# A change to a kernel

A Trainium2 kernel in Tile for eight cores. Each change is traced through the code before it is run; then its result is given, and at the end why.

## The inputs

From the reference program:

~~~python
kernel_name = 'mk_seq_preln_d1_jaxref_r8_46ca5b'
~~~

The reference program's inputs, by name, type and shape, before any split over the cores:

~~~text
L0_attn_x: bfloat16 [8, 512, 128]
L0_attn_Wk: bfloat16 [128, 128]
L0_attn_bk: bfloat16 [128]
L0_attn_Wv: bfloat16 [128, 512]
L0_attn_bv: bfloat16 [512]
L0_attn_Wf: bfloat16 [512, 128]
L0_attn_bf: bfloat16 [128]
L0_ffn_w_q: bfloat16 [128, 512]
L0_ffn_w_k: bfloat16 [128, 512]
L0_ffn_w_gate: bfloat16 [128, 64]
L0_ffn_value_experts: bfloat16 [8, 8, 128, 64]
L0_ffn_output_experts: bfloat16 [8, 8, 64, 128]
~~~

## The kernel

This version passes the check below.

~~~python
from concourse import mybir
F32 = mybir.dt.float32
BF = mybir.dt.bfloat16
HF = mybir.dt.float16
ALU = mybir.AluOpType
ACT = mybir.ActivationFunctionType
AX = mybir.AxisListType
def input_shard_spec():
    return {"L0_attn_x": (("core_a", "core_b", "hbm"), None, None)}
class Plan:
    HOP = 0.19
    def __init__(self, slots):
        self.busy = {e: [] for e in "ADG"}
        self.pe = 0.0
        self.work = {}
        self.slots = {k: [0.0] * n for k, n in slots.items()}
        self.ev = {}
        self.streams = []
    def when(self, *names):
        return max((self.ev.get(n, INF) for n in names), default=0.0)
    def peek(self, eng, cost, after):
        t = after
        for a, b in self.busy[eng]:
            if t + cost <= a:
                break
            t = max(t, b)
        return t
    def op(self, eng, cost, after):
        t = self.peek(eng, cost, after)
        self.busy[eng].append((t, t + cost))
        self.busy[eng].sort()
        return t + cost + self.HOP
    def chain(self, after, *ops):
        for eng, cost in ops:
            after = self.op(eng, cost, after)
        return after
    def rush(self, after, *ops):
        for eng, cost in ops:
            self.op(eng, cost, after)
            after += 0.25 + cost + self.HOP
        return after
    def best(self, after, lean=0.0, **cost):
        e = min(cost, key=lambda e: self.peek(e, cost[e], after) + cost[e] - (lean if e == "G" else 0.0))
        return e, self.op(e, cost[e], after)
    def take(self, tag):
        self.slots[tag].remove(min(self.slots[tag]))
    def give(self, tag, t):
        self.slots[tag].append(t)
    def add(self, prio, gen):
        self.streams.append([prio, gen, next(gen)])
    def start_of(self, req):
        t = max(req[0]() if callable(req[0]) else req[0], self.pe)
        need = {}
        for tag in req[2]:
            need[tag] = need.get(tag, 0) + 1
        for tag, n in need.items():
            have = sorted(self.slots[tag])
            t = max(t, have[n - 1] if len(have) >= n else INF)
        return t
    def run_pe(self, t, cost):
        while cost > 1e-9:
            w = int((t + 8.7) // 3.413)
            slow = 1.6 if w > 4 and self.work.get(w - 1, 0.0) < 1.57 else 1.0
            part = min(cost, ((w + 1) * 3.413 - 8.7 - t) / slow + 1e-6)
            self.work[w] = self.work.get(w, 0.0) + part
            t += part * slow
            cost -= part
        return t
    def run(self):
        while self.streams:
            at = [(self.start_of(x[2]), x[0]() if callable(x[0]) else x[0], i) for i, x in enumerate(self.streams)]
            first = min(at)[0]
            assert first < INF, "no stream can go on"
            t, _, i = min((a for a in at if a[0] <= first + 0.03), key=lambda a: a[1])
            x = self.streams[i]
            for tag in x[2][2]:
                self.take(tag)
            self.pe = self.run_pe(t, x[2][1])
            try:
                x[2] = x[1].send(self.pe + self.HOP)
            except StopIteration:
                del self.streams[i]
INF = float("inf")
PRIO = {
    "pre": [3.15, 3.6, 2.51, 2.64],
    "scores1": 0.63,
    "values1": 1.12,
    "post1": [-0.3, -0.3, -0.3, -0.3],
    "qk2": [2.59, -1.0, 1.48, 3.08],
    "values2": [0.3, 0.58, 0.51, 1.51],
    "scores2": [1.11, 3.61, 0.58, 1.72],
    "attend2": [2.26, 1.21, -0.94, -0.13],
    "out2": [1.87, 2.75, 1.35, -0.5],
}
START = [0.0, 5, 6.78, 11.0]
GELU = {1: [0, 1], 2: [2], 3: [3]}
RS_MIN, RS_MAX = 1e-30, 1e25
def kernel(tc, ins, outs):
    nc = tc.nc
    out = outs[0]
    x_d = ins["L0_attn_x"]
    NT = 4
    gdram = [nc.dram_tensor(f"gate_rows{t}", [64, 128], BF) for t in range(NT)]
    from contextlib import ExitStack
    with ExitStack() as es:
        cst = es.enter_context(tc.sbuf_pool(name="cst", bufs=1))
        per = es.enter_context(tc.sbuf_pool(name="per", bufs=1))
        gp = es.enter_context(tc.sbuf_pool(name="gp", bufs=3))
        g1p = es.enter_context(tc.sbuf_pool(name="g1p", bufs=1))
        wk = es.enter_context(tc.sbuf_pool(name="wk", bufs=2))
        pp = es.enter_context(tc.sbuf_pool(name="pp", bufs=8))
        p2p = es.enter_context(tc.sbuf_pool(name="p2p", bufs=10))
        yp = es.enter_context(tc.sbuf_pool(name="yp", bufs=3))
        ps_sc = es.enter_context(tc.psum_pool(name="ps_sc", bufs=2))
        ps_py = es.enter_context(tc.psum_pool(name="ps_py", bufs=3))
        ps_a1 = es.enter_context(tc.psum_pool(name="ps_a1", bufs=3))
        warm_in = cst.tile([128, 512], BF, name="warm_in")
        nc.gpsimd.memset(warm_in[:].bitcast(F32), 0.0)
        def warm(n):
            wt = ps_sc.tile([128, 512], F32, name="warm", tag="sc")
            for _ in range(n):
                nc.tensor.matmul(wt[:], warm_in[:, 0:128], warm_in[:], start=True, stop=True)
        xb = cst.tile([128, NT, 128], BF, name="xb")
        nc.sync.dma_start(out=xb[:, 0, :], in_=x_d[0, 0:128, :])
        nc.sync.dma_start(out=xb[:, 1:NT, :], in_=x_d[0, 128:512, :].rearrange("(t p) d -> p t d", p=128))
        Wk = cst.tile([128, 128], BF, name="Wk")
        nc.scalar.dma_start(out=Wk[:], in_=ins["L0_attn_Wk"][:, :])
        Wv = cst.tile([128, 512], BF, name="Wv")
        nc.sync.dma_start(out=Wv[:], in_=ins["L0_attn_Wv"][:, :])
        bias = cst.tile([128, 768], BF, name="bias")
        nc.gpsimd.memset(bias[:], 0.0)
        nc.scalar.dma_start(out=bias[0:1, 0:128], in_=ins["L0_attn_bk"][:].unsqueeze(0))
        nc.scalar.dma_start(out=bias[0:1, 128:640], in_=ins["L0_attn_bv"][:].unsqueeze(0))
        nc.scalar.dma_start(out=bias[0:1, 640:768], in_=ins["L0_attn_bf"][:].unsqueeze(0))
        e0 = cst.tile([128, 128], BF, name="e0")
        nc.vector.memset(e0[:], 0.0)
        nc.vector.memset(e0[0:1, :], 1.0)
        Wf = cst.tile([128, 4, 128], BF, name="Wf")
        Wf32 = cst.tile([128, 4, 128], F32, name="Wf32")
        Wg = cst.tile([128, 64], BF, name="Wg")
        nc.sync.dma_start(out=Wg[:], in_=ins["L0_ffn_w_gate"][:, :])
        nc.sync.dma_start(out=Wf[:], in_=ins["L0_attn_Wf"][:, :].rearrange("(c p) d -> p c d", p=128))
        Wq2 = cst.tile([128, 512], BF, name="Wq2")
        nc.sync.dma_start(out=Wq2[:], in_=ins["L0_ffn_w_q"][:, :])
        Wk2 = cst.tile([128, 512], BF, name="Wk2")
        nc.sync.dma_start(out=Wk2[:], in_=ins["L0_ffn_w_k"][:, :])
        VE = cst.tile([128, 8, 8, 64], BF, name="VE")
        for e in range(8):
            nc.sync.dma_start(out=VE[:, :, e, :], in_=ins["L0_ffn_value_experts"][e, :, :, :].rearrange("h d k -> d h k"))
        OE = cst.tile([128, 4, 8, 128], BF, name="OE")
        for h in range(8):
            nc.sync.dma_start(
                out=OE[64 * (h % 2) : 64 * (h % 2) + 64, h // 2, :, :],
                in_=ins["L0_ffn_output_experts"][:, h, :, :].rearrange("e k d -> k e d"),
            )
        ones_f = cst.tile([128, 128], F32, name="ones_f")
        nc.vector.memset(ones_f[:], 1.0)
        id_f = cst.tile([128, 128], F32, name="id_f")
        nc.gpsimd.affine_select(
            out=id_f[:], in_=ones_f[:], pattern=[[-1, 128]], compare_op=ALU.is_equal, fill=0.0, base=0, channel_multiplier=1
        )
        id_h = cst.tile([128, 128], HF, name="id_h")
        nc.vector.tensor_copy(id_h[:], id_f[:])
        id_b = cst.tile([128, 128], BF, name="id_b")
        nc.vector.tensor_copy(id_b[:], id_f[:])
        neg4 = cst.tile([128, 4, 128], BF, name="neg4")
        nc.vector.memset(neg4[:].rearrange("p a q -> p (a q)"), 0.0)
        nc.gpsimd.affine_select(
            out=neg4[:], in_=neg4[:], pattern=[[0, 4], [1, 128]], compare_op=ALU.is_ge, fill=-1e30, base=0, channel_multiplier=-1
        )
        mhalf = cst.tile([128, NT], F32, name="mhalf")
        nc.vector.memset(mhalf[:], -0.5)
        QM = [per.tile([128, 4, 4, 128], HF, name=f"QM{t}") for t in range(NT)]
        qM2 = [per.tile([128, 4, 2, 128], BF, name=f"qM2_{t}") for t in range(NT)]
        zero = cst.tile([128, 256], F32, name="zero")
        nc.vector.memset(zero[:], 0.0)
        nc.vector.memset(QM[0][:].rearrange("p s j q -> p (s j q)").bitcast(F32), 0.0)
        for t in (1, 3):
            nc.scalar.copy(
                QM[t][:].rearrange("p s j q -> p (s j q)").bitcast(F32).rearrange("p (a b) -> p a b", a=4),
                zero[:].unsqueeze(1).to_broadcast([128, 4, 256]),
            )
        KT = per.tile([128, NT, 4, 128], HF, name='KT')
        Qx = [per.tile([128, 16, 4, 8], HF, name=f"Qx{t}") for t in range(NT)]
        Kx = [per.tile([128, 16, 4, 8], HF, name=f"Kx{t}") for t in range(NT)]
        Vh = [per.tile([128, 16, 33], BF, name=f"Vh{t}") for t in range(NT)]
        Vl = [per.tile([128, 16, 32], BF, name=f"Vl{t}") for t in range(NT)]
        V2 = [per.tile([128, 8, 65], BF, name=f"V2_{t}") for t in range(NT)]
        def pads(t):
            nc.gpsimd.memset(Qx[t][:, :, 3, :], 0.0)
            nc.gpsimd.memset(Kx[t][:, :, 3, :], 0.0)
            nc.gpsimd.memset(Vh[t][:, :, 32:33], 1.0)
            nc.gpsimd.memset(V2[t][:, :, 64:65], 1.0)
        kT2 = [per.tile([128, 4, 128], BF, name=f"kT2_{t}") for t in range(NT)]
        x2T_ = [per.tile([128, 2, 128], HF, name=f"x2T{t}") for t in range(NT)]
        gm_ = [per.tile([128, 8, 8], BF, name=f"gm{t}") for t in range(NT)]
        gmB = [None] * NT
        xx1 = [per.tile([128, 128], F32, name=f"xx1_{t}") for t in range(NT)]
        xn = [per.tile([128, 128], F32, name=f"xn{t}") for t in range(NT)]
        own = [per.tile([128, 128], BF, name=f"own{t}") for t in range(NT)]
        every = [per.tile([128, 8, 128], BF, name=f"every{t}") for t in range(NT)]
        late = {}
        def rstd_of(var, n, tag):
            ve = wk.tile([128, n], F32, name=f"ve_{tag}", tag=f"ve_{tag}")
            nc.vector.tensor_scalar(ve[:], var, 1e-5, None, op0=ALU.add)
            r = wk.tile([128, n], F32, name=f"r_{tag}", tag=f"r_{tag}")
            late["r23"] = nc.gpsimd.tensor_tensor(r[:], ve[:], mhalf[:, 0:n], op=ALU.pow)
            return r
        o1 = per.tile([128, NT, 16, 32], F32, name="o1")
        o2 = [per.tile([128, 8, 64], BF, name=f"o2_{t}") for t in range(NT)]
        RS = per.tile([128, NT, 24], F32, name="RS")
        mv1 = per.tile([128, NT, 2], F32, name="mv1")
        SLOTS = {"sc": 2, "a1": 3, "py": 3, "p": 8, "p2": 10}
        pl = Plan(SLOTS)
        safe = False
        def copier(e):
            return {"A": nc.scalar.copy, "D": nc.vector.tensor_copy}[e]
        def mm(n):
            return max(n / 1.95, 25) / 1000 + 0.003
        def ln1(ts):
            for t in ts:
                st = wk.tile([128, 6], F32, name="st", tag="st")
                nc.vector.bn_stats(st[:], xb[:, t, :])
                nc.vector.bn_aggr(mv1[:, t, :], st[:])
            return rstd_of(mv1[:, ts[0] : ts[-1] + 1, 1], len(ts), f"ln1{ts[0]}")
        def prologue(t, r1, t0):
            yield t0, 0.0, []
            pads(t)
            x1 = wk.tile([128, 128], F32, name="x1", tag="x1")
            if t == 1:
                with tc.issue_after(late["kt", 0].ins):
                    nc.vector.tensor_scalar(x1[:], xb[:, t, :], mv1[:, t, 0:1], r1, op0=ALU.subtract, op1=ALU.mult)
            else:
                nc.vector.tensor_scalar(x1[:], xb[:, t, :], mv1[:, t, 0:1], r1, op0=ALU.subtract, op1=ALU.mult)
            qx = Qx[t][:]
            xs = wk.tile([128, 2, 128], HF, name="xs", tag="xs")
            nc.vector.tensor_copy(xs[:, 0, :], x1[:])
            nc.vector.tensor_tensor(xs[:, 1, :], x1[:], xs[:, 0, :], op=ALU.subtract)
            xhv = xs[:, 0, :].rearrange("p (h d) -> p h d", d=8)
            if t:
                pl.op("G", 0.38, t0 + 0.5)
            cp = nc.vector.tensor_copy if t == 0 else nc.gpsimd.tensor_copy
            cp(qx[:, :, 0:2, :], xhv.unsqueeze(2).to_broadcast([128, 16, 2, 8]))
            cp(qx[:, :, 2, :], xs[:, 1, :].rearrange("p (h d) -> p h d", d=8))
            nc.gpsimd.tensor_tensor(xx1[t][:], x1[:], xb[:, t, :], op=ALU.add)
            if t == 0:
                tc.no_sync_barrier()
            tx = pl.chain(t0, ("D", 0.6))
            tq = pl.chain(tx, ("D", 0.23) if t == 0 else ("G", 0.57))
            e = yield tx, 2 * mm(128), ["py"]
            pt = ps_py.tile([128, 2, 128], HF, name="pt", tag="py")
            nc.tensor.transpose(pt[:, 0, :], xs[:, 0, :], id_h[:])
            nc.tensor.transpose(pt[:, 1, :], xs[:, 1, :], id_h[:])
            x1T = wk.tile([128, 2, 128], HF, name="x1T", tag="x1T")
            who, tT = pl.best(e, A=0.264, D=0.2)
            copier(who)(x1T[:], pt[:])
            pl.give("py", tT)
            e = yield max(tq, 0), 4 * mm(128), ["py"]
            qs = qx.rearrange("p (s j) a d -> p s (j a d)", s=4)
            pq = ps_py.tile([128, 4, 128], HF, name="pq", tag="py")
            for s in range(4):
                nc.tensor.transpose(pq[:, s, :], qs[:, s, :], id_h[:])
            if t < 2:
                d = e
                for j in range(4):
                    who, tj = pl.best(e, A=0.478, D=0.331)
                    copier(who)(QM[t][32 * j : 32 * j + 32, :, j, :], pq[32 * j : 32 * j + 32, :, :])
                    d = max(d, tj)
                pl.give("py", d)
                pl.ev["QM", t] = d
            else:
                QT = wk.tile([128, 4, 128], HF, name="QT", tag="QT")
                who, d = pl.best(e, A=0.478, D=0.331)
                copier(who)(QT[:], pq[:])
                pl.give("py", d)
                for j in range(4):
                    nc.sync.dma_start(out=QM[t][32 * j : 32 * j + 32, :, j, :], in_=QT[32 * j : 32 * j + 32, :, :])
                pl.ev["QM", t] = d + 3.0
            e = yield tT, 3 * mm(128), ["py"]
            pk = ps_py.tile([128, 128], F32, name="pk", tag="py")
            nc.tensor.matmul(pk[:], x1T[:, 0, :], Wk[:], start=True, stop=False)
            nc.tensor.matmul(pk[:], x1T[:, 1, :], Wk[:], start=False, stop=False)
            nc.tensor.matmul(pk[:], e0[:], bias[:, 0:128], start=False, stop=True)
            kx = Kx[t][:]
            pkv = pk[:].rearrange("p (h d) -> p h d", d=8)
            nc.vector.tensor_copy(kx[:, :, 0:4:2, :], pkv.unsqueeze(2).to_broadcast([128, 16, 2, 8]))
            late["kx", t] = nc.vector.tensor_tensor(kx[:, :, 1, :], pkv, kx[:, :, 0, :], op=ALU.subtract)
            tk = pl.chain(e, ("D", 0.56))
            pl.give("py", tk)
            pl.ev["kx", t] = tk
            if t == 0:
                warm(5)
            e = yield tk, 4 * mm(128), ["py"]
            ks = kx.rearrange("p (s j) a d -> p s (j a d)", s=4)
            pk2 = ps_py.tile([128, 4, 128], HF, name="pk2", tag="py")
            for s in range(4):
                nc.tensor.transpose(pk2[:, s, :], ks[:, s, :], id_h[:])
            who, d = pl.best(e, A=0.478, D=0.331) if t else ("D", pl.op("D", 0.331, e))
            late["kt", t] = copier(who)(KT[:, t, :, :], pk2[:])
            pl.give("py", d)
            pl.ev["KT", t] = d
            e = yield tT, 3 * mm(512), ["py"]
            pv = ps_py.tile([128, 512], F32, name="pv", tag="py")
            nc.tensor.matmul(pv[:], x1T[:, 0, :], Wv[:], start=True, stop=False)
            nc.tensor.matmul(pv[:], x1T[:, 1, :], Wv[:], start=False, stop=False)
            nc.tensor.matmul(pv[:], e0[:], bias[:, 128:640], start=False, stop=True)
            pvv = pv[:].rearrange("p (h d) -> p h d", d=32)
            nc.scalar.copy(Vh[t][:, :, 0:32], pvv)
            nc.vector.tensor_tensor(Vl[t][:], pvv, Vh[t][:, :, 0:32], op=ALU.subtract)
            d = pl.chain(e, ("A", 0.478), ("D", 0.602))
            pl.give("py", d)
            pl.ev["V", t] = d
        units = []
        for t in range(NT):
            for u in range(2):
                for kb in [t] + list(range(t)):
                    for ss in range(2):
                        units.append((t, u, kb, ss))
        P = {}
        def scores1():
            for n, (t, u, kb, ss) in enumerate(units):
                e = yield (lambda t=t, kb=kb: pl.when(("QM", t), ("KT", kb))), mm(512) * (1 + (kb == t)), ["sc", "p"]
                s_ = 2 * u + ss
                sc = ps_sc.tile([128, 4, 128], F32, name="sc", tag="sc")
                nc.tensor.matmul(sc[:], KT[:, kb, s_, :], QM[t][:, s_, :, :], start=True, stop=kb != t)
                if kb == t:
                    nc.tensor.matmul(sc[:], id_b[:], neg4[:], start=False, stop=True)
                p = pp.tile([128, 4, 128], F32, name="p", tag="p")
                nc.scalar.activation(p[:], sc[:], ACT.Exp)
                x = pl.op("A", 0.478, e)
                pl.give("sc", x)
                hi = p[:].bitcast(BF).rearrange("p h (q two) -> p h q two", two=2)[:, :, :, 1]
                lo = pp.tile([128, 4, 128], BF, name="lo", tag="lo")
                who, d = pl.best(x, D=0.602, G=1.217, lean=0.5)
                (nc.gpsimd if who == "G" else nc.vector).tensor_tensor(lo[:], p[:], hi, op=ALU.subtract)
                P[n] = (hi, lo)
                pl.ev["lo", n] = d
        def values1():
            acc = None
            for n, (t, u, kb, ss) in enumerate(units):
                first = kb == t and ss == 0
                lastkb = kb == (t - 1 if t else 0)
                e = yield (lambda n=n, kb=kb: pl.when(("lo", n), ("V", kb))), 12 * 0.028, ["a1"] if first else []
                hi, lo = P.pop(n)
                if first:
                    acc = ps_a1.tile([128, 8, 33], F32, name="acc", tag="a1")
                for j in range(4):
                    h = 8 * u + 4 * ss + j
                    a = 4 * ss + j
                    nc.tensor.matmul(acc[:, a, :], hi[:, j, :], Vh[kb][:, h, :], start=first and j == 0, stop=False, skip_group_check=True)
                    nc.tensor.matmul(acc[:, a, 0:32], hi[:, j, :], Vl[kb][:, h, :], start=False, stop=False, skip_group_check=True)
                for j in range(4):
                    h = 8 * u + 4 * ss + j
                    a = 4 * ss + j
                    nc.tensor.matmul(acc[:, a, :], lo[:, j, :], Vh[kb][:, h, :], start=False, stop=lastkb, skip_group_check=True)
                pl.give("p", e)
                if lastkb and ss == 1:
                    rs = RS[:, t, 8 * u : 8 * u + 8]
                    nc.vector.reciprocal(rs, acc[:, :, 32])
                    nc.vector.tensor_tensor(
                        o1[:, t, 8 * u : 8 * u + 8, :], acc[:, :, 0:32], rs.unsqueeze(2).to_broadcast([128, 8, 32]), op=ALU.mult
                    )
                    d = pl.chain(e, ("D", 0.45))
                    pl.give("a1", d)
                    if u == 1:
                        pl.ev["o1", t] = d
                        if t in last_of:
                            start_post(last_of[t])
        last_of = GELU
        def start_post(ts):
            n = len(ts)
            g = g1p.tile([128, n, 4, 128], F32, name="g", tag=f"g{n}")
            nc.scalar.activation(
                g[:].rearrange("p t c n -> p (t c n)"), o1[:, ts[0] : ts[-1] + 1, :, :].rearrange("p t h d -> p (t h d)"), ACT.Gelu
            )
            d = pl.op("A", 1.283 + 0.5 * n + 1.283, pl.when(*[("o1", t) for t in ts])) - 1.283
            for i, t in enumerate(ts):
                pl.add(PRIO["post1"][t], post1(t, g[:, i, :, :], d))
        wf_ready = []
        def post1(t, g, t0):
            if not wf_ready:
                wf_ready.append(late["r23"])
                with tc.issue_after(wf_ready[0].ins):
                    nc.gpsimd.tensor_copy(Wf32[:], Wf[:])
            if not safe:
                with tc.issue_after(wf_ready[0].ins):
                    nc.gpsimd.memset(qM2[t][:].rearrange("p c j q -> p (c j q)").bitcast(F32), 0.0)
            e = yield t0, 4 * 0.135, ["py"]
            with tc.high_priority():
                pg = ps_py.tile([128, 4, 128], F32, name="pg", tag="py")
                for c in range(4):
                    nc.tensor.transpose(pg[:, c, :], g[:, c, :], id_f[:])
                gT = wk.tile([128, 4, 128], F32, name="gT", tag="gT")
                who, d = pl.best(e, A=0.478, D=0.598)
                copier(who)(gT[:], pg[:])
                pl.give("py", d)
            e = yield d, 1.0, ["py"]
            with tc.high_priority():
                pw = ps_py.tile([128, 128], F32, name="pw", tag="py")
                nc.tensor.matmul(pw[:], e0[:], bias[:, 640:768], start=True, stop=False)
                for c in range(4):
                    nc.tensor.matmul(pw[:], gT[:, c, :], Wf32[:, c, :], start=False, stop=c == 3)
                nc.vector.tensor_tensor(xn[t][:], pw[:], xx1[t][:], op=ALU.add)
                st = wk.tile([128, 6], F32, name="st2", tag="st")
                nc.vector.bn_stats(st[:], xn[t][:])
                mv = wk.tile([128, 2], F32, name="mv2", tag="mv2")
                nc.vector.bn_aggr(mv[:], st[:])
                r = rstd_of(mv[:, 1:2], 1, "ln2")
                x2 = wk.tile([128, 128], F32, name="x2", tag="x2")
                nc.vector.tensor_scalar(x2[:], xn[t][:], mv[:, 0:1], r[:], op0=ALU.subtract, op1=ALU.mult)
                x2s = wk.tile([128, 2, 128], HF, name="x2s", tag="x2s")
                nc.vector.tensor_copy(x2s[:, 0, :], x2[:])
                nc.vector.tensor_tensor(x2s[:, 1, :], x2[:], x2s[:, 0, :], op=ALU.subtract)
                pl.give("py", pl.op("D", 0.2, e))
                d = pl.rush(e, ("D", 0.75), ("G", 0.5), ("D", 0.7))
            e = yield d, 2 * mm(128), ["py"]
            with tc.high_priority():
                pt = ps_py.tile([128, 2, 128], HF, name="pt2", tag="py")
                nc.tensor.transpose(pt[:, 0, :], x2s[:, 0, :], id_h[:])
                nc.tensor.transpose(pt[:, 1, :], x2s[:, 1, :], id_h[:])
                x2T = x2T_[t]
                who, d = pl.best(e, A=0.264, D=0.2)
                copier(who)(x2T[:], pt[:])
                pl.give("py", d)
                pl.ev["x2T", t] = d
            e = yield d, 2 * mm(64), ["py"]
            with tc.high_priority():
                lg = ps_py.tile([128, 8, 8], F32, name="lg", tag="py")
                lgf = lg[:].rearrange("p h e -> p (h e)")
                nc.tensor.matmul(lgf, x2T[:, 0, :], Wg[:], start=True, stop=False)
                nc.tensor.matmul(lgf, x2T[:, 1, :], Wg[:], start=False, stop=True)
                lmax = wk.tile([128, 8], F32, name="lmax", tag="lmax")
                nc.vector.tensor_reduce(lmax[:], lg[:], axis=AX.X, op=ALU.max)
                th = wk.tile([128, 8], F32, name="th", tag="th")
                nc.scalar.activation(th[:], lmax[:], ACT.Tanh, scale=0.5)
                oh = wk.tile([128, 8, 8], F32, name="oh", tag="oh")
                nc.vector.tensor_tensor(oh[:], lg[:], lmax[:].unsqueeze(2).to_broadcast([128, 8, 8]), op=ALU.is_equal)
                gt = wk.tile([128, 8], F32, name="gt", tag="gt")
                nc.vector.tensor_scalar(gt[:], th[:], 0.5, 0.5, op0=ALU.mult, op1=ALU.add)
                gm = gm_[t]
                nc.vector.tensor_tensor(gm[:], oh[:], gt[:].unsqueeze(2).to_broadcast([128, 8, 8]), op=ALU.mult)
                d = pl.rush(e, ("D", 0.13))
                pl.give("py", d + 0.2)
                d = pl.rush(d, ("A", 0.1), ("D", 0.3))
                pl.ev["gm", t] = d
            e = yield d, mm(128), ["py"]
            with tc.high_priority():
                pgm = ps_py.tile([64, 128], BF, name="pgm", tag="py")
                nc.tensor.transpose(pgm[:], gm[:].rearrange("p h e -> p (h e)"), id_b[:])
                gmT = wk.tile([64, 128], BF, name="gmT", tag="gmT")
                nc.vector.tensor_copy(gmT[:], pgm[:])
                d = pl.op("D", 0.13, e)
                pl.give("py", d)
                nc.sync.dma_start(out=gdram[t][:, :], in_=gmT[:])
                gmB[t] = gp.tile([128, 4, 8, 128], BF, name=f"gmB{t}", tag="gmB")
                for h2 in range(2):
                    src = gdram[t][:, :].rearrange("(hp two e) n -> two hp (e n)", two=2, e=8)[h2, :, :]
                    nc.sync.dma_start(
                        out=gmB[t][64 * h2 : 64 * h2 + 64, :, :, :].rearrange("p hp e n -> p hp (e n)"), in_=src.partition_broadcast(64)
                    )
                pl.ev["gmB", t] = d + 8.5
        def prio(name):
            return lambda: PRIO[name][now.get(name, 0)]
        now = {}
        def qk2():
            for t in range(NT):
                now["qk2"] = t
                x2T = x2T_[t]
                for W in (Wq2, Wk2):
                    e = yield (lambda t=t: pl.when(("x2T", t))), 4 * mm(128), ["py"]
                    pq = ps_py.tile([128, 4, 128], F32, name="pq2", tag="py")
                    for c in range(4):
                        nc.tensor.matmul(pq[:, c, :], W[:, 128 * c : 128 * c + 128], x2T[:, 0, :], start=True, stop=True)
                    if W is Wk2:
                        who, d = pl.best(e, A=0.478, D=0.598)
                        copier(who)(kT2[t][:], pq[:])
                        pl.ev["k2", t] = d
                    else:
                        d = e
                        for j in range(2):
                            who, dj = pl.best(e, A=0.478, D=0.598)
                            copier(who)(qM2[t][64 * j : 64 * j + 64, :, j, :], pq[64 * j : 64 * j + 64, :, :])
                            d = max(d, dj)
                        pl.ev["q2", t] = d
                    pl.give("py", d)
        def values2():
            for t in range(NT):
                now["values2"] = t
                x2T = x2T_[t]
                def gmv(h, t=t):
                    return gm_[t][:, h, :].unsqueeze(1).to_broadcast([128, 64, 8])
                va = None
                G = [None, None]
                tG = [0.0, 0.0]
                vend = 0.0
                for step in ("Y0", "Y1", "Y2", "Y3", "Y4", "Y5", "V0", "Y6", "Y7", "V1"):
                    h = int(step[1])
                    if step[0] == "Y":
                        e = yield (lambda t=t: pl.when(("gm", t))), mm(512), ["py"]
                        if h % 4 == 0:
                            G[h // 4] = wk.tile([128, 4, 64, 8], BF, name="G", tag="G")
                        py = ps_py.tile([128, 64, 8], F32, name="py", tag="py")
                        nc.tensor.matmul(py[:], x2T[:, 0, :], VE[:, h, :, :].rearrange("p e k -> p k e"), start=True, stop=True)
                        Gh = G[h // 4][:, h % 4, :, :]
                        direct = pl.peek("D", 0.602, e) + 0.602
                        ta = pl.peek("A", 0.478, e) + 0.478 + pl.HOP
                        via = min(pl.peek("D", 0.335, ta) + 0.335, pl.peek("G", 1.05, ta) + 1.05)
                        if direct <= via - 0.5:
                            nc.vector.tensor_tensor(Gh, py[:], gmv(h), op=ALU.mult)
                            d = pl.op("D", 0.602, e)
                            pl.give("py", d)
                        else:
                            Y = yp.tile([128, 64, 8], BF, name="Y", tag="Y")
                            nc.scalar.copy(Y[:], py[:])
                            d = pl.op("A", 0.478, e)
                            pl.give("py", d)
                            who, d = pl.best(d, D=0.335, G=1.05, lean=0.4)
                            (nc.gpsimd if who == "G" else nc.vector).tensor_tensor(Gh, Y[:], gmv(h), op=ALU.mult)
                        tG[h // 4] = max(tG[h // 4], d)
                    else:
                        e = yield tG[h], 8 * mm(256), ["a1"] if h == 0 else []
                        if h == 0:
                            va = ps_a1.tile([128, 8, 64], F32, name="va", tag="a1")
                        for x in range(8):
                            nc.tensor.matmul(
                                va[:, 4 * h : 4 * h + 4, :], id_b[:], G[h][:, :, :, x], start=h == 0 and x == 0, stop=x == 7, skip_group_check=True
                            )
                        if h == 1:
                            who, d = pl.best(e, A=0.478, D=0.598)
                            copier(who)(V2[t][:, :, 0:64], va[:])
                            pl.give("a1", d)
                            pl.ev["V2", t] = d
        units2 = [(t, u, kb) for t in range(NT) for u in range(2) for kb in range(t + 1)]
        P2 = {}
        def scores2():
            for n, (t, u, kb) in enumerate(units2):
                now["scores2"] = t
                e = yield (lambda t=t, kb=kb: pl.when(("q2", t), ("k2", kb))), 2 * mm(256), ["sc", "p2"]
                sc = ps_sc.tile([128, 4, 128], F32, name="sc2", tag="sc")
                for c_ in range(2):
                    c = 2 * u + c_
                    nc.tensor.matmul(sc[:, 2 * c_ : 2 * c_ + 2, :], kT2[kb][:, c, :], qM2[t][:, c, :, :], start=c_ == 0, stop=True, skip_group_check=True)
                p = p2p.tile([128, 4, 128], BF, name="p2", tag="p2")
                nc.scalar.activation(p[:], sc[:], ACT.Exp, scale=0.125)
                d = pl.op("A", 0.478, e)
                pl.give("sc", d)
                if kb == t:
                    nc.gpsimd.affine_select(
                        out=p[:], in_=p[:], pattern=[[0, 4], [1, 128]], compare_op=ALU.is_ge, fill=0.0, base=0, channel_multiplier=-1
                    )
                    d = pl.op("G", 0.58, d)
                P2[n] = p
                pl.ev["p2", n] = d
        def attend2():
            acc = None
            for n, (t, u, kb) in enumerate(units2):
                now["attend2"] = t
                e = yield (lambda n=n, kb=kb, t=t: pl.when(("p2", n), ("V2", kb), ("V2", t) if kb == 0 else ("p2", n))), 4 * 0.036, ["a1"] if kb == 0 else []
                p = P2.pop(n)
                if kb == 0:
                    acc = ps_a1.tile([128, 4, 65], F32, name="acc2", tag="a1")
                for c in range(4):
                    nc.tensor.matmul(
                        acc[:, c, :], p[:, c, :], V2[kb][:, 4 * u + c, :], start=kb == 0 and c == 0, stop=kb == t, skip_group_check=True
                    )
                pl.give("p2", e)
                if kb == t:
                    rs = RS[:, t, 16 + 4 * u : 20 + 4 * u]
                    nc.vector.reciprocal(rs, acc[:, :, 64])
                    nc.vector.tensor_tensor(
                        o2[t][:, 4 * u : 4 * u + 4, :], acc[:, :, 0:64], rs.unsqueeze(2).to_broadcast([128, 4, 64]), op=ALU.mult
                    )
                    d = pl.chain(e, ("D", 0.43))
                    pl.give("a1", d)
                    pl.ev["o2", t, u] = d
        def out2():
            for t in range(NT):
                now["out2"] = t
                e = yield (lambda t=t: max(pl.when(("o2", t, 0), ("o2", t, 1), ("gmB", t)), pl.ev["out", t - 3] + 8.5 if t >= 3 else 0.0)), 4 * mm(128), ["py", "a1"]
                po = ps_py.tile([128, 4, 128], BF, name="po", tag="py")
                for hp in range(4):
                    nc.tensor.transpose(po[:, hp, :], o2[t][:, 2 * hp : 2 * hp + 2, :].rearrange("p a k -> p (a k)"), id_b[:])
                if t == NT - 1 and not safe:
                    warm(1)
                pf = ps_a1.tile([128, 128], F32, name="pf", tag="a1")
                for hp in range(4):
                    og = yp.tile([128, 8, 128], BF, name="og", tag="og")
                    nc.vector.tensor_tensor(og[:], po[:, hp, :].unsqueeze(1).to_broadcast([128, 8, 128]), gmB[t][:, hp, :, :], op=ALU.mult)
                    d = pl.op("D", 0.602, e)
                    if hp == 3:
                        pl.give("py", d)
                    e2 = yield d, 8 * mm(128), []
                    for x in range(8):
                        nc.tensor.matmul(pf[:], og[:, x, :], OE[:, hp, x, :], start=hp == 0 and x == 0, stop=hp == 3 and x == 7)
                nc.vector.tensor_tensor(own[t][:], pf[:], xn[t][:], op=ALU.add)
                pl.give("a1", pl.op("D", 0.2, e2))
                pl.ev["out", t] = e2
                if not safe and t < NT - 1:
                    send(t)
        def send(t):
            with tc.collective(replica_groups=[list(range(8))], shared_outs=[every[t][:]], sems=1) as cc:
                (recv,) = cc.sems
                cc.remote_dma_broadcast_einops(every[t][:], own[t][:], remote_sem=recv, repeat="R p f -> S p R f")
                cc.wait_inc(recv, 16, acquire=[every[t][:]])
            nc.sync.dma_start(out=out[:, 128 * t : 128 * t + 128, :].rearrange("r p d -> p r d"), in_=every[t][:])
        ones_b = cst.tile([128, 128], BF, name="ones_b")
        nc.gpsimd.memset(ones_b[:], 1.0)
        nc.gpsimd.memset(QM[2][:].rearrange("p s j q -> p (s j q)").bitcast(F32), 0.0)
        flag = per.tile([128, 2], BF, name="flag")
        flags = per.tile([128, 8, 2], BF, name="flags")
        bad_i = per.tile([1, 1], mybir.dt.int32, name="bad_i")
        def guard():
            e = yield (lambda: pl.when(("o2", NT - 1, 0), ("o2", NT - 1, 1))), 0.0, []
            allr = RS[:].rearrange("p t c -> p (t c)")
            c1 = wk.tile([128, 24 * NT], F32, name="c1", tag="c1")
            nc.vector.tensor_scalar(c1[:], allr, RS_MIN, None, op0=ALU.is_ge)
            c2 = wk.tile([128, 24 * NT], F32, name="c2", tag="c2")
            nc.vector.scalar_tensor_tensor(c2[:], allr, RS_MAX, c1[:], op0=ALU.is_le, op1=ALU.mult)
            okp = wk.tile([128, 1], BF, name="okp", tag="okp")
            nc.vector.tensor_reduce(okp[:], c2[:], axis=AX.X, op=ALU.min)
            e = yield pl.chain(e, ("D", 0.4)), 0.05, ["py"]
            cnt = ps_py.tile([128, 1], F32, name="cnt", tag="py")
            nc.tensor.matmul(cnt[:], ones_b[:], okp[:], start=True, stop=True)
            nc.vector.tensor_scalar(flag[:], cnt[:].to_broadcast([128, 2]), 127.5, None, op0=ALU.is_lt)
            pl.give("py", pl.op("D", 0.1, e))
            with tc.collective(replica_groups=[list(range(8))], shared_outs=[flags[:]], sems=1) as cc:
                (recv,) = cc.sems
                cc.remote_dma_broadcast_einops(flags[:], flag[:], remote_sem=recv, repeat="R p f -> S p R f")
                cc.wait_inc(recv, 16, acquire=[flags[:]])
            m4 = wk.tile([1, 4, 2], F32, name="m4", tag="m4")
            nc.gpsimd.tensor_tensor(m4[:], flags[0:1, 0:4, :], flags[0:1, 4:8, :], op=ALU.add)
            nc.gpsimd.tensor_tensor(m4[:, 0:2, :], m4[:, 0:2, :], m4[:, 2:4, :], op=ALU.add)
            nc.gpsimd.tensor_tensor(m4[:, 0, :], m4[:, 0, :], m4[:, 1, :], op=ALU.add)
            nc.gpsimd.tensor_copy(bad_i[:], m4[:, 0, 0:1])
        def row_softmax(srow, w, scale, prob, rs):
            m = wk.tile([128, 1], F32, name="m", tag="m")
            nc.vector.tensor_reduce(m[:], srow, axis=AX.X, op=ALU.max)
            nc.vector.tensor_scalar(m[:], m[:], -scale, None, op0=ALU.mult)
            l = wk.tile([128, 1], F32, name="l", tag="l")
            nc.scalar.activation(prob, srow, ACT.Exp, scale=scale, bias=m[:], accum_out=l[:])
            nc.vector.reciprocal(rs[:], l[:])
        def safe1():
            for t in range(NT):
                w = 128 * (t + 1)
                for h in range(16):
                    s_, j = h // 4, h % 4
                    yield 0.0, 1.0, []
                    sc = ps_sc.tile([128, 512], F32, name="sc", tag="sc")
                    nc.tensor.matmul(
                        sc[:, 0:w].rearrange("p (t k) -> p t k", k=128), QM[t][:, s_, j, :], KT[:, 0 : t + 1, s_, :], start=True, stop=False
                    )
                    nc.tensor.matmul(sc[:, w - 128 : w], neg4[:, 0, :], id_b[:], start=False, stop=True)
                    p = pp.tile([128, 512], F32, name="p", tag="p")
                    rs = wk.tile([128, 1], F32, name="rs", tag="rs")
                    row_softmax(sc[:, 0:w], w, 1.0, p[:, 0:w], rs)
                    pt = ps_py.tile([128, NT, 128], F32, name="ptf", tag="py")
                    for kb in range(t + 1):
                        nc.tensor.transpose(pt[:, kb, :], p[:, 128 * kb : 128 * kb + 128], id_f[:])
                    pT = pp.tile([128, NT, 128], F32, name="pTf", tag="p")
                    nc.vector.tensor_copy(pT[:, 0 : t + 1, :], pt[:, 0 : t + 1, :])
                    hi = pT[:].bitcast(BF).rearrange("p h (q two) -> p h q two", two=2)[:, :, :, 1]
                    lo = pp.tile([128, NT, 128], BF, name="lo", tag="lo")
                    nc.vector.tensor_tensor(lo[:, 0 : t + 1, :], pT[:, 0 : t + 1, :], hi[:, 0 : t + 1, :], op=ALU.subtract)
                    acc = ps_a1.tile([128, 32], F32, name="acc", tag="a1")
                    for kb in range(t + 1):
                        nc.tensor.matmul(acc[:], hi[:, kb, :], Vh[kb][:, h, 0:32], start=kb == 0, stop=False)
                        nc.tensor.matmul(acc[:], hi[:, kb, :], Vl[kb][:, h, :], start=False, stop=False)
                        nc.tensor.matmul(acc[:], lo[:, kb, :], Vh[kb][:, h, 0:32], start=False, stop=kb == t)
                    nc.vector.tensor_scalar(o1[:, t, h, :], acc[:], rs[:], None, op0=ALU.mult)
                pl.ev["o1", t] = 0.0
                if t in last_of:
                    start_post(last_of[t])
        def safe2():
            for t in range(NT):
                w = 128 * (t + 1)
                for h in range(8):
                    c, j = h // 2, h % 2
                    yield (lambda t=t: pl.when(("q2", t), ("k2", t), ("V2", t))), 1.0, []
                    sc = ps_sc.tile([128, 512], F32, name="sc2", tag="sc")
                    for kb in range(t + 1):
                        nc.tensor.matmul(sc[:, 128 * kb : 128 * kb + 128], qM2[t][:, c, j, :], kT2[kb][:, c, :], start=kb == 0, stop=False)
                    nc.tensor.matmul(sc[:, w - 128 : w], neg4[:, 0, :], id_b[:], start=False, stop=True)
                    p = p2p.tile([128, 512], BF, name="p2", tag="p2")
                    rs = wk.tile([128, 1], F32, name="rs", tag="rs")
                    row_softmax(sc[:, 0:w], w, 0.125, p[:, 0:w], rs)
                    pt = ps_py.tile([128, NT, 128], BF, name="ptb", tag="py")
                    for kb in range(t + 1):
                        nc.tensor.transpose(pt[:, kb, :], p[:, 128 * kb : 128 * kb + 128], id_b[:])
                    pT = p2p.tile([128, NT, 128], BF, name="pTb", tag="p2")
                    nc.vector.tensor_copy(pT[:, 0 : t + 1, :], pt[:, 0 : t + 1, :])
                    acc = ps_a1.tile([128, 64], F32, name="acc2", tag="a1")
                    for kb in range(t + 1):
                        nc.tensor.matmul(acc[:], pT[:, kb, :], V2[kb][:, h, 0:64], start=kb == 0, stop=kb == t)
                    nc.vector.tensor_scalar(o2[t][:, h, :], acc[:], rs[:], None, op0=ALU.mult)
                    if h % 4 == 3:
                        pl.ev["o2", t, h // 4] = 0.0
        def pre(t, t0):
            yield (lambda: max(t0, pl.when(("kx", 0)) - 0.2)), 0.0, []
            yield (lambda: pl.when(("KT", 0)) - 0.4), 0.0, []
            if t not in late:
                if t == 1:
                    r = ln1([1])
                else:
                    with tc.issue_after(late["kt", 0].ins):
                        r = ln1([2, 3])
                    d = pl.chain(t0, ("D", 0.62), ("G", 0.66))
                    pl.op("G", 0.55 + 4 * 0.45, d)
                    pl.op("A", 1.9, t0 - 2.0)
                for i in [1] if t == 1 else [2, 3]:
                    late[i] = r[:, i - 2 : i - 1] if i > 1 else r
            yield from prologue(t, late[t], t0 + 1.0)
        with tc.manual_schedule(engines={mybir.EngineType.PE}):
            warm(10)
            ra = ln1([0])
            pl.add(-2, prologue(0, ra[:, 0:1], 3.2))
            for t in (1, 2, 3):
                pl.add(PRIO["pre"][t], pre(t, START[t]))
            pl.add(PRIO["scores1"], scores1())
            pl.add(PRIO["values1"], values1())
            for i, stream in enumerate((qk2, values2, scores2, attend2, out2)):
                pl.add(prio(stream.__name__), stream())
            pl.add(-1, guard())
            pl.run()
        safe = True
        tc.no_sync_barrier()
        bad = nc.values_load(bad_i[0:1, 0:1], min_val=0, max_val=8)
        with tc.If(bad != 0, preferred_fallthrough_block=False):
            pl = Plan(SLOTS)
            pl.ev.update({("QM", t): 0.0 for t in range(NT)})
            with tc.manual_schedule(engines={mybir.EngineType.PE}):
                pl.add(1, safe1())
                pl.add(2, safe2())
                pl.add(3, out2())
                pl.add(2.4, qk2())
                pl.add(2.5, values2())
                pl.run()
            for t in range(NT - 1):
                send(t)
        send(NT - 1)
~~~

## The check

Each version is built for the chip and then run in the instruction-level simulator with its race detector on. The run must end, and the outputs must be finite and agree with the reference within bounds. A version can fail by a data race, a semaphore race, a deadlock, NaN or inf, wrong values, a read of memory that it has not written, or a refusal by the build. The simulator fills memory that was never written with NaN and refuses most reads of bytes that still belong to an earlier tile. Tile gives a tile its slot at its first write; tiles of one tag take their slots in the order in which the code first writes them, while other ready work may be reordered; a deadlock over slots is found when the kernel is built.

## Change 1, to the kernel above

~~~diff
--- before.py
+++ after.py
@@ -82,17 +82,17 @@
                 del self.streams[i]
 INF = float("inf")
 PRIO = {
-    "pre": [3.15, 3.6, 2.51, 2.64],
-    "scores1": 0.63,
-    "values1": 1.12,
-    "post1": [-0.3, -0.3, -0.3, -0.3],
-    "qk2": [2.59, -1.0, 1.48, 3.08],
-    "values2": [0.3, 0.58, 0.51, 1.51],
-    "scores2": [1.11, 3.61, 0.58, 1.72],
-    "attend2": [2.26, 1.21, -0.94, -0.13],
-    "out2": [1.87, 2.75, 1.35, -0.5],
+    "pre": [0.19, 0.19, 0.19, 0.19],
+    "scores1": 2.42,
+    "values1": 3.06,
+    "post1": [-0.03, 2.22, 1.22, 0.4],
+    "qk2": [2.19, 1.01, -0.5, -0.6],
+    "values2": [0.96, 0.96, 0.46, 0.47],
+    "scores2": [1.35, 2.8, 3.1, -0.54],
+    "attend2": [0.43, -0.04, 2.25, -0.62],
+    "out2": [3.34, 3.74, 0.66, 2.62],
 }
-START = [0.0, 5, 6.78, 11.0]
+START = [0.0, 5, 8.42, 20.13]
 GELU = {1: [0, 1], 2: [2], 3: [3]}
 RS_MIN, RS_MAX = 1e-30, 1e25
 def kernel(tc, ins, outs):
~~~

### Trace

1. The diff, hunk by hunk.
 - One hunk, the `PRIO` table: every stream's priority changes. `"pre"` becomes 0.19 throughout; `"scores1"` 2.42, `"values1"` 3.06; `"post1"` goes from four equal values of -0.3 to `[-0.03, 2.22, 1.22, 0.4]`; `qk2`, `values2`, `scores2`, `attend2` and `out2` change as well.
 - The same hunk, `START`: `[0.0, 5, 6.78, 11.0]` becomes `[0.0, 5, 8.42, 20.13]`.
 - No shape, index, tile, pool or semaphore line changes. What changes is the order in which `Plan.run` resumes the generators, hence the written order of PE instructions and of first writes in tags `py`, `a1`, `sc`, `gmB` and others that several streams share.

2. How the order arises. `run` computes `start_of` for every stream, then picks `min((a for a in at if a[0] <= first + 0.03), key=lambda a: a[1])`. Every ready stream starts at `self.pe`, so the lowest priority number wins. Code is written inside `with tc.manual_schedule(engines={mybir.EngineType.PE})`, which by its name fixes the PE's order as written, while other engines may be reordered. Only `sc`, `a1`, `py`, `p`, `p2` are counted by the plan. Tags `x1T`, `xs`, `g1`, `gmB`, `G` are not counted, so order alone must protect them.

3. Do the counted tags stay safe? `pl.give` runs in a generator only after the releasing instruction has been written, and `take` needs a given slot. A third-next `py` or `a1` tile is therefore always written after the readers that free one. This holds for any priorities. The holders of `a1` (`values1`, `values2`, `attend2`) wait on scores, `py` steps and `p2`, none of which needs `a1`. `attend2` takes its slot only once `("V2", t)` is set. These tags close.

4. `x1T`, two buffers: could prologue 3 write its `pk` matmuls before prologue 1's `pv` matmuls? Prologue 1 starts at about 6, prologue 2 at 9.42, prologue 3 at 21.13. The gap between 1 and 3 was about 6 and is now about 15, and `pre` at 0.19 precedes most streams. The new starts loosen this one.

5. Names in `late`. `late["kt", 0]` is set just before `pl.ev["KT", 0]`, and `pre` yields on `pl.when(("KT", 0)) - 0.4`, so it exists before `tc.issue_after(late["kt", 0].ins)`. `late["r23"]` is set by every `rstd_of`, so `wf_ready` finds it. Nothing is read unset.

6. `gmB`, three buffers, four tiles. `gmB[3]` may be written in code before `out2(0)`, now priority 3.34, has read `gmB[0]`. Its DMA is on the sync queue, not in the fixed PE order. `out2(0)` needs `gmB[0]`, `o2[0]` and PE work, none of which waits on `gmB[3]`. The PE reaches `out2(0)` and the slot frees. No cycle is formed.

7. `g`, pool `g1p`, `bufs=1`, `tag=f"g{n}"`. With `GELU = {1: [0, 1], 2: [2], 3: [3]}`, tag `g2` is used once per pass and tag `g1` twice, for t=2 and then t=3. The gelu of t=3 needs the slot of t=2, which frees only after post1(2)'s `nc.tensor.transpose(pg[:, c, :], g[:, c, :], id_f[:])`. Question: can post1(3)'s transposes be written on the PE before post1(2)'s? The old equal priorities gave no reason to; now t=3 has 0.4 and t=2 has 1.22.

8. Main plan. post1(2) at 1.22 beats `scores1` 2.42 and `values1` 3.06 whenever it is ready with a `py` slot. The sixteen t=3 units of `values1` lie between the two gelus, and they depend on prologue 3, which starts after 21 and adds 3.0 for `QM`. post1(2) very likely gets its first step well before post1(3) exists. The main plan looks sound here, though not by a counted slot.

9. The `If` plan is also built. It adds `pl.add(1, safe1())`, `pl.add(2, safe2())`, `pl.add(3, out2())`, 2.4 and 2.5 for `qk2` and `values2`. `safe1` calls `start_post(last_of[t])`, and that does `pl.add(PRIO["post1"][t], post1(t, g[:, i, :, :], d))`. So the changed `"post1"` numbers act in this plan too, against `safe1` at 1.

10. The loop of `safe1` by hand. Each head does `yield 0.0, 1.0, []`: always ready, no slots, 1.0 of PE time.
 - After t=1 (32 heads, pe at least 32), post1(0) at -0.03 and post1(1) at 2.22 are added. post1(0) runs ahead of `safe1`; post1(1) waits.
 - After t=2 (48 heads), `start_post([2])` writes the gelu into `g` tag `g1` and adds post1(2) at 1.22. `safe1` then yields its next head at 1.
 - For all sixteen heads of t=3 both streams start at `pe`; `safe1` at 1 is below 1.22 and is chosen every time. post1(2) writes no transpose.
 - After head 64, `start_post([3])` writes the second `g1` gelu and adds post1(3) at 0.4. `safe1` ends.

11. Is post1(3) perhaps not ready at that point? `d` comes from `pl.op("A", ..., pl.when(("o1", 3)))`, and here `pl.ev["o1", t] = 0.0`. The fresh plan's "A" list has early gaps: t=0,1 take 0 to 3.566, t=2 about 3.57 to 6.63, t=3 about 6.63 to 9.70, far below a pe above 64. Even if post1(0)'s few copies are in that list, they sit at pe above 32. Slots: `py` has three, `safe1` takes none in the plan, and post1(0)'s are given back. Both are ready at `pe`; 0.4 wins over 1.22 and 2.22.

12. The order written is therefore: gelu g(2), gelu g(3), PE transposes of post1(3), later PE transposes of post1(2). g(3) cannot take the only `g1` slot until g(2) is released; the release needs post1(2)'s transposes; these follow post1(3)'s transposes in the fixed PE order; those read g(3). The cycle is closed. With the old -0.3 for every t, below `safe1`'s 1, post1(2) went first during t=3's heads, so the cycle is new.

13. Could post1(2) get in while post1(3) waits between its steps? post1(3)'s first step already writes all four transposes of g(3), so any later turn of post1(2) comes too late for the PE order.

14. Weighing. The fault sits in a branch the data may never take, but Tile allocates slots for the branch's instructions at build time, so it does not depend on `bad`. It follows from fixed numbers, not from timing. No other fault was found. The forecast is a slot deadlock over tag `g1`, found when the kernel is built.

Verdict before the run: it deadlocks (chance of passing: 5 in 100).

### Result

The version deadlocked.

~~~text
concourse.bass_interp.DeadlockException: Deadlock detected!
Tile g_4028 (needed by I-4029, InstActivation from kernel.py::373) is waiting for a slot of tag 'g1' of pool 'g1p' (bufs=1); all of that tag's slots are held by g_3482.
If the tiles on a line above must be live at the same time, raise bufs= for their tag or give some of them another tag.
Core 0, ins I-4031, InstMatmult from kernel.py::392 deadlocked waiting for instruction I-4029, InstActivation from kernel.py::373 to complete in instruction I-4031
Core 0, ins I-4032, InstMatmult from kernel.py::392 deadlocked waiting for instruction I-4029, InstActivation from kernel.py::373 to complete in instruction I-4032
Core 0, ins I-4032, InstMatmult from kernel.py::392 deadlocked waiting for instruction I-4031, InstMatmult from kernel.py::392 to start in instruction I-4032
Core 0, ins I-4033, InstMatmult from kernel.py::392 deadlocked waiting for instruction I-4031, InstMatmult from kernel.py::392 to start in instruction I-4033
Core 0, ins I-4034, InstMatmult from kernel.py::392 deadlocked waiting for instruction I-4033, InstMatmu
~~~

## Trying a fix

Steps 9 to 13 found it: g_4028, filled by I-4029, is g(3); g_3482, the holder of `g1`, is g(2); I-4031 is among post1(3)'s transposes. Only the `If` plan needs the old -0.3, so `start_post` supplies it there and the changed table keeps ordering the main plan.

~~~diff
--- before.py
+++ after.py
@@ -376,5 +376,5 @@
             d = pl.op("A", 1.283 + 0.5 * n + 1.283, pl.when(*[("o1", t) for t in ts])) - 1.283
             for i, t in enumerate(ts):
-                pl.add(PRIO["post1"][t], post1(t, g[:, i, :, :], d))
+                pl.add(-0.3 if safe else PRIO["post1"][t], post1(t, g[:, i, :, :], d))
         wf_ready = []
         def post1(t, g, t0):
~~~

With `safe` true, post1(2) at -0.3 beats `safe1` at 1 during the heads of t=3, so its transposes precede those of post1(3). The other priorities of that plan are literals and it never reads `START`, so its order is again the passing kernel's. No space or count is added. The main plan keeps every changed number; the risk left is a fault there, such as three post1 streams meeting on a two-buffer tag like `gT`, which looks unlikely. Chance of passing: 88 in 100.

The patched version passed the check.

The run confirms that the changed tables build and pass in the main plan once `start_post` uses -0.3 under `safe`; the patched version was not run on a chip. The patch cures the fault for the check. It gives up the changed `"post1"` numbers in the `If` plan and leaves the `g1` slot shared, guarded by written order alone. A tag of its own for each gelu in `start_post` is another place to mend, untested here.

## Why change 1 failed

The rule is that a tile waiting for a slot of a full tag must not have its readers written, on an engine of fixed order, ahead of the readers that must free that slot. It comes from the code (`bufs=1`, `manual_schedule` on the PE) and from the message. Before the change, -0.3 against `safe1`'s 1 put post1(2)'s transposes first; no count in the plan guarded the slot.

On a chip. The build stops while the instructions are being ordered, so no program exists and nothing reaches a chip.

The trace in hindsight. Steps 9 to 12 decided the verdict, and they hold. Step 3 leaves `out2`, which takes `["py", "a1"]`, out of its list of `a1` holders. While `out2` holds them it waits on its own vector work and PE steps and asks the plan for no further slot, so the closing of that tag stands.

The ids show which plan the cycle is in. One t=3 head of `safe1` writes 9 tiles and 25 instructions, 34 ids, and sixteen heads use 544. After `g_3482` and its activation come ids 3484 to 4027, exactly 544, then `g_4028`. Nothing of post1(2) lies between, so the cycle is in the `If` plan.

The patched version keeps the main plan of the change as it was and passes. That bears out the outcome that steps 4, 6 and 8 expected, with no deadlock in that order. It does not prove the estimated times on which steps 4 and 8 lean.

To carry over. When stream priorities change in a kernel whose PE order is fixed as written, list each tag that the planner does not count and that has fewer slots than tiles, and check the order of its users in every plan that reads those priorities, the conditional branch included.
